# A change to a kernel

A Trainium2 kernel in raw Bass. Each change is traced through the code before it is run; then its result is given, and at the end why.

## The inputs

From the reference program:

~~~python
kernel_name = 'mk_seq_preln_d1_jaxref_r8_98e748'
_drawn_inputs = setup_inputs
def setup_inputs(seed: int=0):
    np.random.seed(seed)
    _w = jnp.asarray
    def _L0_attn_setup():
        import jax, jax.numpy as jnp
        import numpy as np
        FEATS = 128
        HEAD = 16
        HEAD_DIM = FEATS // HEAD
        EPS = 1e-12
        def _l2norm(t):
            n = jnp.sqrt(jnp.sum(t * t, axis=-1, keepdims=True))
            return t / jnp.maximum(n, EPS)
        key = jax.random.key(seed)
        ks = jax.random.split(key, 10)
        s = 0.02
        inp = {'x': jax.random.normal(ks[0], (4, 256, FEATS), dtype=jnp.float32), 'Wq': jax.random.normal(ks[1], (FEATS, FEATS), dtype=jnp.float32) * s, 'bq': jnp.zeros((FEATS,), dtype=jnp.float32), 'Wk': jax.random.normal(ks[2], (FEATS, FEATS), dtype=jnp.float32) * s, 'bk': jnp.zeros((FEATS,), dtype=jnp.float32), 'Wv': jax.random.normal(ks[3], (FEATS, FEATS), dtype=jnp.float32) * s, 'bv': jnp.zeros((FEATS,), dtype=jnp.float32), 'Wo': jax.random.normal(ks[4], (FEATS, FEATS), dtype=jnp.float32) * s, 'bo': jnp.zeros((FEATS,), dtype=jnp.float32), 'm': jnp.full((HEAD,), 0.5, dtype=jnp.float32)}
        return inp
    _L0_attn_in = _L0_attn_setup()
    def _L0_ffn_setup():
        import jax, jax.numpy as jnp
        import numpy as np
        B, S, H, E, K = (4, 256, 128, 8, 2)
        F = 4 * H
        key = jax.random.key(seed)
        ks = jax.random.split(key, 6)
        s_h = 1.0 / np.sqrt(H)
        s_f = 1.0 / np.sqrt(F)
        return {'x': jax.random.normal(ks[0], (B, S, H), dtype=jnp.float32), 'Wg': jax.random.uniform(ks[1], (E, H), minval=-s_h, maxval=s_h, dtype=jnp.float32), 'w1': jax.random.uniform(ks[2], (E, H, F), minval=-s_h, maxval=s_h, dtype=jnp.float32), 'b1': jax.random.uniform(ks[3], (E, F), minval=-s_h, maxval=s_h, dtype=jnp.float32), 'w2': jax.random.uniform(ks[4], (E, F, H), minval=-s_f, maxval=s_f, dtype=jnp.float32), 'b2': jax.random.uniform(ks[5], (E, H), minval=-s_f, maxval=s_f, dtype=jnp.float32)}
    _L0_ffn_in = _L0_ffn_setup()
    _d = {'L0_attn_x': _L0_attn_in['x'], 'L0_attn_Wq': _L0_attn_in['Wq'], 'L0_attn_bq': _L0_attn_in['bq'], 'L0_attn_Wk': _L0_attn_in['Wk'], 'L0_attn_bk': _L0_attn_in['bk'], 'L0_attn_Wv': _L0_attn_in['Wv'], 'L0_attn_bv': _L0_attn_in['bv'], 'L0_attn_Wo': _L0_attn_in['Wo'], 'L0_attn_bo': _L0_attn_in['bo'], 'L0_attn_m': _L0_attn_in['m'], 'L0_ffn_Wg': _L0_ffn_in['Wg'], 'L0_ffn_w1': _L0_ffn_in['w1'], 'L0_ffn_b1': _L0_ffn_in['b1'], 'L0_ffn_w2': _L0_ffn_in['w2'], 'L0_ffn_b2': _L0_ffn_in['b2']}
    _x0 = _d['L0_attn_x']
    _d['L0_attn_x'] = jax.random.normal(jax.random.fold_in(jax.random.key(seed), 1), (16, 256, 128), dtype=_x0.dtype)
    del _x0
    return _d
def setup_inputs(seed=0):
    import zlib
    import numpy as np
    out = dict(_drawn_inputs(seed))
    spreads = {'L0_attn_bq': (0.0, 0.597),
     'L0_attn_bk': (0.0, 0.298),
     'L0_attn_bv': (0.0, 0.297),
     'L0_attn_bo': (0.0, 0.1),
     'L0_attn_m': (0.5, 0.6)}
    factors = {'L0_attn_Wk': 3.393, 'L0_attn_Wv': 3.557, 'L0_ffn_b1': 8.0, 'L0_ffn_b2': 6.768}
    for name, (base, spread) in spreads.items():
        noise = np.random.default_rng([zlib.crc32(name.encode()), seed]).standard_normal(out[name].shape)
        drawn = base * np.exp(spread * noise) if base else spread * noise
        out[name] = jnp.asarray(drawn.astype(out[name].dtype))
    for name, factor in factors.items():
        out[name] = (out[name] * factor).astype(out[name].dtype)
    return out
~~~

## The kernel

This version passes the check below. Parts that the changes do not touch are left out, as marked.

~~~python
from contextlib import ExitStack
import numpy as np
import concourse.bass as bass
from concourse import mybir
P = 128
F32 = mybir.dt.float32
F32R = mybir.dt.float32r
BF16 = mybir.dt.bfloat16
I32 = mybir.dt.int32
ALU = mybir.AluOpType
ACT = mybir.ActivationFunctionType
AX = mybir.AxisListType.X
LN_EPS = 1e-5
L2_EPS = 1e-12
def moe_block(nc, x, Wq, bq, Wk, bk, Wv, bv, Wo, bo, m, Wg, w1, b1, w2, b2, out, xs, ys):
    NB, S, D = x.shape
    HEADS = m.shape[0]
    HD = D // HEADS
    E, _, F = w1.shape
    FC = F // P
    K = 2
    T = NB * S
    NT = T // P
    G = 4
    NG = NT // G
    BG = G * P // S
    TB = S // P
    REGION = T + P
    ROW = D + 1
    NS = K * NT + E - 1
    ESH = (E - 1).bit_length()
    U = 8
    NR = (NS + 1) // U
    HALF = U // 2 + 1
    SENT_OUT = K * T
    assert D == P and (NS + 1) % U == 0 and HALF * ESH < 16 and NG % 2 == 0 and NG >= 4 and E == NG
    x_v = x.rearrange("b (u p) f -> p (b u) f", p=P)
    out_v = out.rearrange("b (u p) f -> p (b u) f", p=P)
    ys_v = ys.rearrange("(k t p) f -> p k t f", k=K, p=P)
    with ExitStack() as ctx:
        def sb(name, shape, dt=F32):
            return ctx.enter_context(nc.sbuf_tensor(name, shape, dt))
        def pb(name, shape, dt=F32):
            return ctx.enter_context(nc.psum_tensor(name, shape, dt))
        def sem(name):
            return ctx.enter_context(nc.semaphore(name))
        xin = sb("xin", [P, NT, D])
        x2 = sb("x2", [P, NT, D])
        w1s = sb("w1s", [P, E, F])
        w1h = sb("w1h", [P, E, F], F32R)
        w1l = sb("w1l", [P, E, F], F32R)
        w2s = sb("w2s", [P, E, FC * D])
        w2hl = sb("w2hl", [P, E, FC * 2 * D], F32R)
        w2p = w2hl[:].rearrange("p e (c h d) -> p e c h d", c=FC, h=2)
        b2bc = sb("b2bc", [P, E, D])
        bobc = sb("bobc", [P, D])
        bocol = sb("bocol", [P, 1])
        wqk = sb("wqk", [P, 2 * D])
        wv = sb("wv", [P, D])
        wog = sb("wog", [P, D + E])
        wgrow = sb("wgrow", [E, D])
        wgT = sb("wgT", [P, E])
        bog = sb("bog", [P, G, E])
        brow = sb("brow", [1, 3 * D])
        ring = sb("ring", [P, E * F])
        b1row = ring[0:1, :].rearrange("p (e f) -> p e f", e=E)
        mcol = sb("mcol", [P, 1])
        ident = sb("ident", [P, P])
        headmask = sb("headmask", [P, P])
        negmean = sb("negmean", [P, P])
        onerow = sb("onerow", [1, P])
        tri = sb("tri", [P, P], BF16)
        ones = sb("ones", [P, P], BF16)
        eps = sb("eps", [P, 1])
        warm = sb("warm", [P, 2])
        enum = sb("enum", [P, G, K, E])
        enumi = sb("enumi", [P, G, K, E], I32)
        regbase = sb("regbase", [P, G, E])
        regbasei = sb("regbasei", [P, G, E], I32)
        dest = sb("dest", [P, NT, K], I32)
        sidx = sb("sidx", [1, NS])
        sidxi = sb("sidxi", [1, NS], I32)
        padrow = sb("padrow", [P, ROW])
        stats = sb("stats", [P, 2 * G, 6])
        sv = sb("sv", [P, 2 * G, 2])
        md = sb("md", [P, 2 * G])
        var = sb("var", [P, 2 * G])
        std = sb("std", [P, 2 * G])
        rstd = sb("rstd", [P, 2 * G])
        mms = sb("mms", [P, 2 * G])
        shift = sb("shift", [P, 2 * G])
        stdall = sb("stdall", [P, NT])
        rall = sb("rall", [P, NT])
        xn = sb("xn", [P, 2, G, D])
        xnT = sb("xnT", [P, G, P])
        sq = sb("sq", [P, G * 2 * HEADS, HD])
        n2 = sb("n2", [P, G * 2 * HEADS])
        nrm = sb("nrm", [P, G * 2 * HEADS])
        rn = n2
        qk = sb("qk", [P, 2, G, 2 * D])
        qT = sb("qT", [P, G, P])
        xk = sb("xk", [P, BG * D])
        woT, borep = xk[:, 0:D], xk[:, D:2 * D]
        mt = sb("mt", [P, BG * D])
        gm = sb("gm", [P, BG, D + E])
        row = sb("row", [P, 2, G, K, ROW])
        ux = sb("ux", [P, G, E])
        uxall = sb("uxall", [P, NT, E])
        u = sb("u", [P, G, E])
        best = sb("best", [P, G, E])
        bestall = sb("bestall", [P, NT, E])
        bidx = sb("bidx", [P, G, E], mybir.dt.uint32)
        bidxf = sb("bidxf", [P, G, K])
        sel = sb("sel", [P, 2, G, K, E])
        mask = sb("mask", [P, G, E], BF16)
        msum = sb("msum", [P, E])
        seen = sb("seen", [P, E], BF16)
        pos = sb("pos", [P, G, E])
        spos = sb("spos", [P, G, K, E])
        slot = sb("slot", [P, 2, G, K], I32)
        cnt = sb("cnt", [1, E])
        cnti = sb("cnti", [1, E], I32)
        tilesi = sb("tilesi", [1, E], I32)
# ... lines 124 to 148 left out
        y = ring[:, U * ROW + 2 * F:U * ROW + 2 * F + U * D].rearrange("p (u d) -> p u d", u=U)
        R = 4
        yback = w1s[:].rearrange("p e f -> p (e f)").rearrange("p (r k g d) -> p r k g d", r=R, k=K, g=G)
        psX = pb("psX", [P, 512])
        psQK = pb("psQK", [P, 1024])
        psQ = pb("psQ", [P, 512])
        psKV = pb("psKV", [P, 512])
        psG = pb("psG", [P, 512])
        psO = pb("psO", [P, 1024])
        psXK, psMT = psKV[:, 0:BG * D], psKV[:, BG * D:2 * BG * D]
        psGM = psG[:, 0:BG * (D + E)].rearrange("p (b f) -> p b f", b=BG)
        psPos = psG[:, 320:320 + G * E].rearrange("p (g e) -> p g e", g=G)
        psCnt = psG[0:1, 384:384 + E]
        psUX = psG[:, 352:352 + G * E].rearrange("p (g e) -> p g e", g=G)
        psO4 = psO[:].rearrange("p (a q) -> p a q", a=2)[:, :, 0:2 * (D + E)].rearrange("p a (b f) -> p a b f", b=2)
        psXT = [psX[:, 0:P], psO[:, 512:512 + P]]
        psH = [psQK[:, 0:F], psQK[:, 512:512 + F]]
        psHT = [psQ, psKV]
        psY = [psO[:, 0:2 * D], psG[:, 0:2 * D]]
        s_xin = [sem(f"s_xin{i}") for i in range(3)]
        s_wa = sem("s_wa")
        s_wb = sem("s_wb")
        s_w2 = sem("s_w2")
        s_b2 = sem("s_b2")
        s_zero = sem("s_zero")
        s_const = sem("s_const")
        s_iota = sem("s_iota")
        s_cf = sem("s_cf")
        s_ea = sem("s_ea")
        s_eb = sem("s_eb")
        s_hm = sem("s_hm")
        s_pw = sem("s_pw")
        s_w = sem("s_w")
        s_ws = sem("s_ws")
        s_bo = sem("s_bo")
        s_w2h = sem("s_w2h")
        s_w2l = sem("s_w2l")
        s_st = sem("s_st")
        s_st2 = sem("s_st2")
        s_half = sem("s_half")
        s_var = sem("s_var")
        s_std = sem("s_std")
        s_rstd = sem("s_rstd")
        s_shift = sem("s_shift")
        s_xn = sem("s_xn")
        s_psX = sem("s_psX")
        s_xnT = sem("s_xnT")
        s_psQK = sem("s_psQK")
        s_sq = sem("s_sq")
        s_n2r = sem("s_n2r")
        s_n2 = sem("s_n2")
        s_nrm = sem("s_nrm")
        s_rn = sem("s_rn")
        s_qk = sem("s_qk")
        s_psQ = sem("s_psQ")
        s_psXK = sem("s_psXK")
        s_qT = sem("s_qT")
        s_xk = sem("s_xk")
        s_psMT = sem("s_psMT")
        s_mt = sem("s_mt")
        s_psGM = sem("s_psGM")
        s_gm = sem("s_gm")
        s_psO = sem("s_psO")
        s_xb = sem("s_xb")
        s_x2 = sem("s_x2")
        s_psU = sem("s_psU")
        s_ux = sem("s_ux")
        s_u2 = sem("s_u2")
        s_u = sem("s_u")
        s_best = sem("s_best")
        s_bidx = sem("s_bidx")
        s_bf = sem("s_bf")
        s_sel = sem("s_sel")
        s_mask = sem("s_mask")
        s_msum = sem("s_msum")
        s_row = sem("s_row")
        s_free = sem("s_free")
        s_psW = sem("s_psW")
        s_w1 = sem("s_w1")
        s_w1h = sem("s_w1h")
        s_w1l = sem("s_w1l")
        s_psPos = sem("s_psPos")
        s_seen = sem("s_seen")
        s_pos = sem("s_pos")
        s_sp = sem("s_sp")
        s_slot = sem("s_slot")
        s_scat = [sem(f"s_scat{i}") for i in range(2)]
        s_cnt = sem("s_cnt")
        s_tb = sem("s_tb")
        s_ptab = sem("s_ptab")
        s_tab = sem("s_tab")
        s_pad = sem("s_pad")
        s_pad2 = sem("s_pad2")
        s_dt = sem("s_dt")
        s_dlog = sem("s_dlog")
        s_elog = sem("s_elog")
        s_gt = sem("s_gt")
        s_gate = sem("s_gate")
        s_xt = [sem(f"s_xt{i}") for i in range(U)]
        s_psXT = sem("s_psXT")
        s_xTh = sem("s_xTh")
        s_xTl = sem("s_xTl")
        s_psH = sem("s_psH")
        s_h = sem("s_h")
        s_psHT = sem("s_psHT")
        s_hTh = sem("s_hTh")
        s_hTl = sem("s_hTl")
        s_psY = sem("s_psY")
        s_yl = sem("s_yl")
        s_y = sem("s_y")
        s_back = [sem(f"s_back{i}") for i in range(U)]
        s_yb = [sem(f"s_yb{i}") for i in range(R)]
        s_o0 = sem("s_o0")
        s_o1 = sem("s_o1")
        s_o = sem("s_o")
        s_out = sem("s_out")
        block = ctx.enter_context(nc.Block())
        def after(eng, s, v):
            if not isinstance(v, int) or v > 0:
                eng.wait_ge(s, v)
        STEPS = range(-2, NG + 6)
        def group(g):
            return 0 <= g < NG
        def norm(n):
            a, b = group(n + 2), group(n - 1)
            return (0 if a else G, 2 * G if b else G, n + 3) if a or b else None
        def run_slots(one, eng, packed=False):
            def round(s0, i):
                e = []
                if packed:
                    v = eng.value_load(epack[0:1, bass.ds(i, 1)], min_val=0, max_val=(E ** HALF - 1) * (1 + 2 ** 16))
                    e = [(v >> (j // HALF * 16 + j % HALF * ESH)) & (E - 1) for j in range(U + 2)]
                for b in range(U):
                    if not (isinstance(s0, int) and s0 + b >= NS):
                        one(s0 + b, b, i, e)
            for i in range(NR):
                round(i * U, i)
        def pads(eng, experts, s):
            eng.wait_ge(s_ptab, 1)
            at = [eng.value_load(ptab[0:1, e:e + 1], min_val=0, max_val=E * REGION - P) for e in experts]
            for r in at:
                eng.dma_start(xs[bass.ds(r, P), :], padrow[:]).then_inc(s, 16)
        def tiles_of(t, g):
            return t[:, bass.ds(g * G, G)]
        @block.sync
        def _(sp):
            def vector(v):
                return v.rearrange("(a f) -> a f", a=1)
            sp.dma_start(xin[:, 0:G, :], x_v[:, 0:G, :]).then_inc(s_xin[0], 16)
            sp.dma_start(wgrow[:], Wg).then_inc(s_ea, 16)
            sp.dma_start(wqk[:, 0:D], Wq).then_inc(s_wa, 16)
            sp.dma_start(wqk[:, D:2 * D], Wk).then_inc(s_wa, 16)
            sp.dma_start(brow[0:1, 0:D], vector(bq)).then_inc(s_ea, 16)
            sp.dma_start(brow[0:1, D:2 * D], vector(bk)).then_inc(s_ea, 16)
            sp.dma_start(wog[:, 0:D], Wo).then_inc(s_ea, 16)
            sp.dma_start(brow[0:1, 2 * D:3 * D], vector(bv)).then_inc(s_ea, 16)
            sp.dma_start(wv[:], Wv).then_inc(s_wa, 16)
            sp.dma_start(bocol[:], bo.rearrange("(f a) -> f a", a=1)).then_inc(s_bo, 16)
            sp.dma_start(bobc[:], bo.partition_broadcast(P)).then_inc(s_bo, 16)
            sp.dma_start(xin[:, G:2 * G, :], x_v[:, G:2 * G, :]).then_inc(s_xin[1], 16)
            sp.wait_ge(s_ea, 16 * 5)
            sp.wait_ge(s_wa, 16 * 3)
            sp.wait_ge(s_bo, 16 * 2)
            sp.dma_start(xin[:, 2 * G:NT, :], x_v[:, 2 * G:NT, :]).then_inc(s_xin[2], 16)
            sp.dma_start(b1row[:], b1.rearrange("e f -> (e f)").rearrange("(a e f) -> a e f", a=1, e=E)).then_inc(s_wb, 16)
            sp.dma_start(w1s[:], w1.rearrange("e d f -> d e f")).then_inc(s_wb, 16)
            sp.dma_start(w2s[:].rearrange("p e (c d) -> p e c d", c=FC),
                         w2.rearrange("e (c p) d -> p e c d", p=P)).then_inc(s_w2, 16)
            sp.dma_start(b2bc[:], b2.partition_broadcast(P)).then_inc(s_b2, 16)
            sp.wait_ge(s_zero, 2)
            sp.dma_start(xs[E * REGION:E * REGION + P, :], padrow[:]).then_inc(s_pad, 16)
            sp.sem_inc(s_free, 2)
            for n in range(NG - 2):
                sp.wait_ge(s_scat[n % 2], (n // 2 + 1) * (16 * G * K))
                sp.sem_inc(s_free, 1)
            pads(sp, range(E // 2), s_pad)
            def region_row(s):
                return sp.value_load(rtab[0:1, bass.ds(s, 1)], min_val=0, max_val=E * REGION)
            sp.wait_ge(s_tab, 1)
            first = [region_row(s) for s in range(2)]
            sp.wait_ge(s_pad, 16 * (E // 2 + 1))
            sp.wait_ge(s_pad2, 16 * (E - E // 2))
            sp.wait_ge(s_w1, E)
            for p in range(2):
                sp.wait_ge(s_scat[p], NG // 2 * 16 * G * K)
            def load(s, b, i, e):
                after(sp, s_back[b], 16 * i)
                r = first[s] if s < len(first) else region_row(s)
                sp.dma_start(xt[:, b, :], xs[bass.ds(r, P), :]).then_inc(s_xt[b], 16)
            run_slots(load, sp)
            for b in range(U):
                sp.wait_ge(s_back[b], 16 * ((NS - 1 - b) // U + 1))
            for c in range(NG):
                if c >= R:
                    sp.wait_ge(s_o, c - R + 1)
                for k in range(K):
                    sp.dma_start(yback[:, c % R, k], ys_v[:, k, c * G:(c + 1) * G, :]).then_inc(s_yb[c % R], 16)
            sp.wait_ge(s_out, 16 * NG)
        @block.gpsimd
        def _(pool):
            pool.memset(ident[:], 0.0)
            pool.memset(negmean[:], -1.0 / D)
            pool.memset(onerow[:], 1.0 / D)
            pool.memset(eps[:], LN_EPS)
            pool.memset(headmask[:], 1.0)
            pool.memset(tri[:], 1.0)
            pool.memset(padrow[:], 0.0)
            pool.memset(ones[:], 1.0)
            pool.memset(onee[:], 1.0)
            pool.memset(etabf[:], 0.0)
            for j in range(HALF):
                pool.memset(powers[0:1, j:j + 1], float(E ** j))
            pool.memset(seen[:], 0.0).then_inc(s_zero, 1)
            pool.wait_ge(s_zero, 1)
            pool.affine_select(out=ident[:], in_=ident[:], compare_op=ALU.not_equal, fill=1.0, base=0,
                               pattern=[[-1, P]], channel_multiplier=1)
            pool.affine_select(out=tri[:], in_=tri[:], compare_op=ALU.is_ge, fill=0.0, base=-1,
                               pattern=[[1, P]], channel_multiplier=-1)
            hm = headmask[:].rearrange("p (h d) -> p h d", h=HEADS)
            pool.affine_select(out=hm, in_=hm, compare_op=ALU.is_ge, fill=0.0, base=0,
                               pattern=[[-HD, HEADS], [0, HD]], channel_multiplier=1).then_inc(s_const, 1)
            pool.wait_ge(s_const, 1)
            pool.affine_select(out=hm, in_=hm, compare_op=ALU.is_ge, fill=0.0, base=HD - 1,
                               pattern=[[HD, HEADS], [0, HD]], channel_multiplier=-1).then_inc(s_const, 1)
            pool.iota(padrow[:, D:ROW].bitcast(I32), pattern=[[0, 1]], base=SENT_OUT,
                      channel_multiplier=0).then_inc(s_zero, 1)
            pool.iota(enumi[:], pattern=[[0, G], [0, K], [1, E]], base=0, channel_multiplier=0)
            pool.iota(regbasei[:], pattern=[[0, G], [REGION, E]], base=0, channel_multiplier=0)
            pool.iota(dest[:], pattern=[[P, NT], [T, K]], base=0, channel_multiplier=1)
            pool.iota(sidxi[:], pattern=[[1, NS]], base=0, channel_multiplier=0).then_inc(s_iota, 1)
            pool.wait_ge(s_bo, 32)
            for c in range(3):
                pool.wait_ge(s_xin[c], 16)
                n = G if c < 2 else NT - 2 * G
                t0 = c * G
                for q in range(t0, t0 + n, G):
                    pool.tensor_tensor(x2[:, q:q + G, :], xin[:, q:q + G, :],
                                       bobc[:].unsqueeze(1).to_broadcast([P, G, D]), ALU.add).then_inc(s_xb, 1)
            xs_bound = pool.to_reg(E * REGION - 1)
            ys_bound = pool.to_reg(K * T - 1)
            for g in range(NG):
                p = g % 2
                pool.wait_ge(s_slot, g + 1)
                pool.wait_ge(s_row, g + 1)
                for j in range(G):
                    for k in range(K):
                        pool.indirect_dma_start(
                            out=xs, out_offset=bass.IndirectOffsetOnAxis(ap=slot[:, p, j, k:k + 1], axis=0),
                            in_=row[:, p, j, k, :], in_offset=None,
                            bounds_check=xs_bound, oob_is_err=False).then_inc(s_scat[p], 16)
            def put(s, b, i, e):
                pool.wait_ge(s_y, s + 1)
                pool.indirect_dma_start(
                    out=ys, out_offset=bass.IndirectOffsetOnAxis(ap=xt[:, b, D:ROW].bitcast(I32), axis=0),
                    in_=y[:, b, :], in_offset=None,
                    bounds_check=ys_bound, oob_is_err=False).then_inc(s_back[b], 16)
            run_slots(put, pool)
        @block.tensor
        def _(pe):
            def centred(dst, src, bias):
                mm = pe.matmul(dst, negmean[:], src, start=True, stop=bias is None)
                if bias is not None:
                    mm = pe.matmul(dst, onerow[:], bias, start=False, stop=True)
                return mm
            pe.wait_ge(s_zero, 2)
            pe.wait_ge(s_const, 2)
            pe.wait_ge(s_ea, 16 * 5)
            pe.transpose(psQ[:, 0:E], wgrow[:], ident[0:E, 0:E]).then_inc(s_pw, 1)
            pe.transpose(psX[:, 0:D], wog[:, 0:D], ident[:]).then_inc(s_pw, 1)
            pe.wait_ge(s_wa, 16 * 3)
            centred(psQK[:, 0:2 * D], wqk[:], brow[0:1, 0:2 * D]).then_inc(s_pw, 1)
            centred(psO[:, 0:D], wv[:], brow[0:1, 2 * D:3 * D]).then_inc(s_pw, 1)
            pe.wait_ge(s_ws, 1)
            centred(psG[:, 0:E], wgT[:], None).then_inc(s_pw, 1)
            pe.wait_ge(s_w, 3)
            pe.wait_ge(s_ws, 3)
            pe.matmul(psKV[:, 0:E], woT[:], wgT[:], start=True, stop=True)
            pe.matmul(psKV[:, E:2 * E], borep[:], wgT[:], start=True, stop=True).then_inc(s_pw, 1)
            def turn_x(g):
                if group(g):
                    after(pe, s_qT, g - 1)
                    if g == 0:
                        pe.wait_ge(s_ws, 2)
                    pe.wait_ge(s_xn, g + 1)
                    for j in range(G):
                        mm = pe.transpose(psX[:, j * P:(j + 1) * P], xn[:, g % 2, j, :], ident[:])
                    mm.then_inc(s_psX, 1)
            def project(g):
                if group(g):
                    pe.wait_ge(s_xnT, g + 1)
                    if g == 0:
                        pe.wait_ge(s_w, 3)
                    after(pe, s_qk, g)
                    for j in range(G):
                        mm = pe.matmul(psQK[:, j * 2 * D:(j + 1) * 2 * D], xnT[:, j, :], wqk[:], start=True, stop=True)
                    mm.then_inc(s_psQK, 1)
            def share_of_x(g):
                if group(g):
                    pe.wait_ge(s_xnT, g + 1)
                    after(pe, s_gm, g)
                    after(pe, s_pos, g - 1)
                    for j in range(G):
                        mm = pe.matmul(psUX[:, j, :], xnT[:, j, :], wgT[:], start=True, stop=True)
                    mm.then_inc(s_psU, 1)
            def keys_of_x(g):
                if group(g):
                    pe.wait_ge(s_qk, g + 1)
                    after(pe, s_mt, g)
                    for b in range(BG):
                        for t in range(TB):
                            mm = pe.matmul(psXK[:, b * D:(b + 1) * D], xn[:, g % 2, b * TB + t, :],
                                           qk[:, g % 2, b * TB + t, D:2 * D], start=t == 0, stop=t == TB - 1)
                    mm.then_inc(s_psXK, 1)
            def turn_q(g):
                if group(g):
                    pe.wait_ge(s_qk, g + 1)
                    after(pe, s_qT, g)
                    pe.wait_ge(s_xnT, min(g + 2, NG))
                    for j in range(G):
                        mm = pe.transpose(psX[:, j * P:(j + 1) * P], qk[:, g % 2, j, 0:D], ident[:])
                    mm.then_inc(s_psQ, 1)
            def values(g):
                if group(g):
                    pe.wait_ge(s_xk, g + 1)
                    pe.matmul(psMT, wv[:], xk[:], start=True, stop=True).then_inc(s_psMT, 1)
            def out_weights(g):
                if group(g):
                    pe.wait_ge(s_mt, g + 1)
                    pe.wait_ge(s_ux, g + 1)
                    for b in range(BG):
                        mm = pe.matmul(psGM[:, b, :], mt[:, b * D:(b + 1) * D], wog[:], start=True, stop=True)
                    mm.then_inc(s_psGM, 1)
            def attend(g):
                if group(g):
                    pe.wait_ge(s_qT, g + 1)
                    pe.wait_ge(s_gm, g + 1)
                    after(pe, s_x2, g)
                    for j in range(G):
                        mm = pe.matmul(psO4[:, j // 2, j % 2, :], qT[:, j, :], gm[:, j // TB, :], start=True, stop=True)
                    mm.then_inc(s_psO, 1)
            def places(g):
                if group(g):
                    pe.wait_ge(s_mask, g + 1)
                    after(pe, s_seen, g)
                    after(pe, s_pos, g)
                    pe.wait_ge(s_gm, min(g + 2, NG))
                    pe.matmul(psPos, tri[:], mask[:], start=True, stop=False)
                    for j in range(G - 1):
                        pe.matmul(psPos[:, j + 1:G, :], ones[:], mask[:, j:j + 1, :].to_broadcast([P, G - 1 - j, E]),
                                  start=False, stop=False)
                    pe.matmul(psPos, ones[:], seen[:].unsqueeze(1).to_broadcast([P, G, E]),
                              start=False, stop=True).then_inc(s_psPos, 1)
            def centre_w1(e):
                if 0 <= e < E:
                    pe.wait_ge(s_wb, 32)
                    after(pe, s_w1, e)
                    centred(psQ[:], w1s[:, e, :], b1row[0:1, e, :]).then_inc(s_psW, 1)
            def count():
                pe.wait_ge(s_seen, NG)
                pe.wait_ge(s_pos, NG)
                pe.matmul(psCnt, ones[:, 0:1], seen[:], start=True, stop=True).then_inc(s_cnt, 1)
            for n in STEPS:
                centre_w1(n - 2)
                out_weights(n - 1)
                turn_x(n + 1)
                places(n - 2)
                if n - 2 == NG - 1:
                    count()
                attend(n - 1)
                share_of_x(n)
                keys_of_x(n)
                project(n + 1)
                turn_q(n)
                values(n)
            pe.wait_ge(s_tab, 1)
            pe.wait_ge(s_w1h, E)
            pe.wait_ge(s_w1l, E)
            pe.wait_ge(s_w2l, E)
            def turn_in(s, b, i):
                q = b % 2
                pe.wait_ge(s_xt[b], (i + 1) * 16)
                after(pe, s_xTl, s - 1)
                pe.transpose(psXT[q], xt[:, b, 0:D], ident[:]).then_inc(s_psXT, 1)
            def up(s, b, e):
                q = b % 2
                pe.wait_ge(s_xTl, s + 1)
                after(pe, s_h, s - 1)
                pe.matmul(psH[q], xTh[:, q, :], w1h[:, bass.ds(e, 1), :], start=True, stop=False)
                pe.matmul(psH[q], xTh[:, q, :], w1l[:, bass.ds(e, 1), :], start=False, stop=False)
                pe.matmul(psH[q], xTl[:, q, :], w1h[:, bass.ds(e, 1), :], start=False, stop=True).then_inc(s_psH, 1)
            def turn_h(s, b):
                q = b % 2
                pe.wait_ge(s_h, s + 1)
                after(pe, s_hTl, s - 1)
                for c in range(FC):
                    mm = pe.transpose(psHT[q][:, c * P:(c + 1) * P], h[:, q, c * P:(c + 1) * P], ident[:])
                mm.then_inc(s_psHT, 1)
            def down(s, b, e):
                q = b % 2
                pe.wait_ge(s_hTl, s + 1)
                after(pe, s_y, s - 1)
                for c in range(FC):
                    at, w = slice(c * P, (c + 1) * P), c * 2 * D
                    pe.matmul(psY[q], hTh[:, q, at], w2hl[:, bass.ds(e, 1), w:w + 2 * D], start=c == 0, stop=False)
                for c in range(FC):
                    at, w = slice(c * P, (c + 1) * P), c * 2 * D
                    mm = pe.matmul(psY[q][:, 0:D], hTl[:, q, at], w2hl[:, bass.ds(e, 1), w:w + D],
                                   start=False, stop=c == FC - 1)
                mm.then_inc(s_psY, 1)
            turn_in(0, 0, 0)
            turn_in(1, 1, 0)
            def one(s, b, i, e):
                static = isinstance(s, int)
                if static and s == 0:
                    up(0, 0, e[1])
                if not (static and s + 2 >= NS):
                    turn_in(s + 2, (b + 2) % U, i + (b + 2) // U)
                if not (static and s + 1 >= NS):
                    up(s + 1, (b + 1) % U, e[b + 2])
                turn_h(s, b)
                if not (static and s == 0):
                    down(s - 1, (b - 1) % U, e[b])
                if static and s == NS - 1:
                    down(s, b, e[b + 1])
            run_slots(one, pe, True)
        @block.scalar
        def _(act):
            act.dma_start(mcol[:], m.rearrange("(h a) -> h a", a=1).to_broadcast([HEADS, HD])).then_inc(s_hm, 16)
            act.wait_ge(s_hm, 16)
            act.activation(mcol[:], mcol[:], ACT.Exp, scale=-1.0).then_inc(s_eb, 1)
            act.wait_ge(s_eb, 3)
            act.activation(mcol[:], mcol[:], ACT.Exp, scale=-float(np.log(S))).then_inc(s_eb, 1)
            def rows(g):
                if group(g):
                    act.wait_ge(s_free, g + 1)
                    act.wait_ge(s_shift, norm(g + 1)[2])
                    for j in range(G):
                        a = act.activation(row[:, g % 2, j, :, 0:D], tiles_of(x2, g)[:, j:j + 1, :].to_broadcast([P, K, D]),
                                           ACT.Identity, bias=shift[:, G + j:G + j + 1], scale=rstd[:, G + j:G + j + 1])
                    a.then_inc(s_row, 1)
            def turned_x(g):
                if group(g):
                    act.wait_ge(s_psX, g + 1)
                    after(act, s_psU, g)
                    act.copy(xnT[:], psX[:].rearrange("p (g t) -> p g t", g=G)).then_inc(s_xnT, 1)
            def deviation(n):
                if norm(n):
                    lo, hi, m = norm(n)
                    act.wait_ge(s_var, m)
                    act.activation(std[:, lo:hi], var[:, lo:hi], ACT.Sqrt, bias=eps[:, 0:1], scale=1.0 / D).then_inc(s_std, 1)
            def squares(g):
                if group(g):
                    act.wait_ge(s_psQK, g + 1)
                    after(act, s_n2r, g)
                    act.activation(sq[:].rearrange("p a d -> p (a d)"), psQK[:], ACT.Square).then_inc(s_sq, 1)
            def keys(g):
                if group(g):
                    act.wait_ge(s_psXK, g + 1)
                    act.copy(xk[:], psXK).then_inc(s_xk, 1)
            def normalised(g):
                if group(g):
                    act.wait_ge(s_shift, norm(g - 2)[2])
                    for j in range(G):
                        a = act.activation(xn[:, g % 2, j, :], tiles_of(xin, g)[:, j, :], ACT.Identity,
                                           bias=shift[:, j:j + 1], scale=rstd[:, j:j + 1])
                    a.then_inc(s_xn, 1)
            def turned_q(g):
                if group(g):
                    act.wait_ge(s_psQ, g + 1)
                    act.copy(qT[:], psX[:].rearrange("p (g t) -> p g t", g=G)).then_inc(s_qT, 1)
            def norms(g):
                if group(g):
                    act.wait_ge(s_n2, g + 1)
                    act.activation(nrm[:], n2[:], ACT.Sqrt).then_inc(s_nrm, 1)
            def out_weights(g):
                if group(g):
                    act.wait_ge(s_psGM, g + 1)
                    act.copy(gm[:], psGM).then_inc(s_gm, 1)
            def high_w1(e):
                if 0 <= e < E:
                    act.wait_ge(s_w1, e + 1)
                    act.copy(w1h[:, e, :], w1s[:, e, :]).then_inc(s_w1h, 1)
            def high_w2(e):
                if 0 <= e < E:
                    act.wait_ge(s_w2, 16)
                    act.copy(w2p[:, e, :, 0, :], w2s[:, e, :].rearrange("p (c d) -> p c d", c=FC)).then_inc(s_w2h, 1)
# ... lines 635 to 650 left out
            def turned_in(s, b):
                act.wait_ge(s_psXT, s + 1)
                after(act, s_psH, s - 1)
                act.copy(xTh[:, b % 2, :], psXT[b % 2]).then_inc(s_xTh, 1)
            def high(s, b):
                act.wait_ge(s_psHT, s + 1)
                after(act, s_psY, s - 1)
                act.copy(hTh[:, b % 2], psHT[b % 2][:]).then_inc(s_hTh, 1)
            turned_in(0, 0)
            turned_in(1, 1)
            def one(s, b, i, e):
                act.wait_ge(s_psH, s + 1)
                after(act, s_psHT, s - 1)
                act.activation(h[:, b % 2, :], psH[b % 2], ACT.Gelu).then_inc(s_h, 1)
                if not (isinstance(s, int) and s + 2 >= NS):
                    turned_in(s + 2, b)
                high(s, b)
            run_slots(one, act)
            act.wait_ge(s_gate, 1)
            for c in range(NG):
                act.wait_ge(s_yb[c % R], (c // R + 1) * 16 * K)
                for j in range(G):
# ... lines 673 to 675 left out
                if c >= 1:
                    act.wait_ge(s_o, c)
                    act.dma_start(out_v[:, (c - 1) * G:c * G, :], x2[:, (c - 1) * G:c * G, :]).then_inc(s_out, 16)
            act.wait_ge(s_o, NG)
            act.dma_start(out_v[:, NT - G:NT, :], x2[:, NT - G:NT, :]).then_inc(s_out, 16)
        @block.vector
        def _(dve):
# ... lines 683 to 691 left out
            def weights():
                dve.wait_ge(s_pw, 1)
                dve.tensor_copy(wgT[:], psQ[:, 0:E]).then_inc(s_ws, 1)
                dve.wait_ge(s_pw, 2)
                dve.tensor_copy(woT[:], psX[:, 0:D]).then_inc(s_ws, 1)
                dve.wait_ge(s_bo, 32)
                dve.tensor_copy(borep[:], bocol[:].to_broadcast([P, P])).then_inc(s_ws, 1)
                dve.wait_ge(s_pw, 3)
                dve.tensor_tensor(wqk[:], psQK[:, 0:2 * D], wqk[:], ALU.add).then_inc(s_w, 1)
# ... lines 701 to 705 left out
                dve.tensor_copy(wog[:, D:D + E], psKV[:, 0:E]).then_inc(s_ws, 1)
                dve.tensor_copy(bog[:], psKV[:, E:2 * E].unsqueeze(1).to_broadcast([P, G, E])).then_inc(s_ws, 1)
                dve.wait_ge(s_eb, 4)
                dve.wait_ge(s_const, 2)
# ... lines 710 to 712 left out
            def stats_of_x(g):
                if group(g):
                    dve.wait_ge(s_xin[min(g, 2)], 16)
                    for j in range(G):
                        b = dve.bn_stats(stats[:, j, :], tiles_of(xin, g)[:, j, :])
                    b.then_inc(s_st, 1)
            def stats_of_x2(g):
                if group(g):
                    dve.wait_ge(s_x2, g + 1)
                    for j in range(G):
                        b = dve.bn_stats(stats[:, G + j, :], tiles_of(x2, g)[:, j, :])
                    b.then_inc(s_st2, 1)
            def moments(n):
                if norm(n):
                    lo, hi, m = norm(n)
                    after(dve, s_st, min(n + 3, NG))
                    after(dve, s_st2, n)
                    dve.tensor_tensor(sv[:, lo:hi], stats[:, lo:hi, 1:3], stats[:, lo:hi, 4:6], ALU.add)
                    dve.tensor_tensor(md[:, lo:hi], stats[:, lo:hi, 1], stats[:, lo:hi, 4], ALU.subtract).then_inc(s_half, 1)
            def squared(n):
                if norm(n):
                    lo, hi, m = norm(n)
                    dve.wait_ge(s_half, 2 * m - 1)
                    dve.tensor_tensor(md[:, lo:hi], md[:, lo:hi], md[:, lo:hi], ALU.mult).then_inc(s_half, 1)
            def variance(n):
                if norm(n):
                    lo, hi, m = norm(n)
                    dve.wait_ge(s_half, 2 * m)
                    dve.scalar_tensor_tensor(out=var[:, lo:hi], in0=md[:, lo:hi], scalar=D / 4.0, in1=sv[:, lo:hi, 1],
                                             op0=ALU.mult, op1=ALU.add).then_inc(s_var, 1)
# ... lines 743 to 756 left out
            def sums_of_squares(g):
                if group(g):
                    dve.wait_ge(s_sq, g + 1)
                    dve.tensor_reduce(n2[:], sq[:], AX, ALU.add).then_inc(s_n2r, 1)
            def bounded(g):
                if group(g):
                    dve.wait_ge(s_n2r, g + 1)
                    dve.tensor_scalar(n2[:], n2[:], L2_EPS * L2_EPS, None, ALU.max).then_inc(s_n2, 1)
            def inverse_norms(g):
                if group(g):
                    dve.wait_ge(s_nrm, g + 1)
                    dve.reciprocal(rn[:], nrm[:]).then_inc(s_rn, 1)
            def unit_qk(g):
                if group(g):
                    dve.wait_ge(s_rn, g + 1)
                    dve.tensor_tensor(qk[:, g % 2].rearrange("p g (h d) -> p (g h) d", d=HD),
                                      psQK[:].rearrange("p (a d) -> p a d", d=HD),
                                      rn[:].unsqueeze(2).to_broadcast([P, G * 2 * HEADS, HD]), ALU.mult).then_inc(s_qk, 1)
            def heads(g):
                if group(g):
                    dve.wait_ge(s_psMT, g + 1)
                    dve.tensor_tensor(mt[:].rearrange("p (b f) -> p b f", b=BG),
                                      psMT.rearrange("p (b f) -> p b f", b=BG),
                                      headmask[:].unsqueeze(1).to_broadcast([P, BG, D]), ALU.mult).then_inc(s_mt, 1)
            def share_of_x(g):
                if group(g):
                    dve.wait_ge(s_psU, g + 1)
                    dve.tensor_tensor(ux[:], psUX, tiles_of(stdall, g).unsqueeze(2).to_broadcast([P, G, E]),
                                      ALU.mult).then_inc(s_ux, 1)
            def share_and_bias(g):
                if group(g):
                    dve.wait_ge(s_ux, g + 1)
                    dve.tensor_tensor(tiles_of(uxall, g), ux[:], bog[:], ALU.add).then_inc(s_u2, 1)
            def attended(g):
                if group(g):
                    dve.wait_ge(s_psO, g + 1)
                    dve.wait_ge(s_u2, g + 1)
                    dve.tensor_tensor(u[:].rearrange("p (a b) e -> p a b e", a=2), psO4[:, :, :, D:D + E],
                                      tiles_of(uxall, g).rearrange("p (a b) e -> p a b e", a=2), ALU.add).then_inc(s_u, 1)
                    dve.wait_ge(s_xb, g + 1)
                    x2g = tiles_of(x2, g).rearrange("p (a b) d -> p a b d", a=2)
                    dve.tensor_tensor(x2g, psO4[:, :, :, 0:D], x2g, ALU.add).then_inc(s_x2, 1)
            def largest(g):
                if group(g):
                    dve.wait_ge(s_u, g + 1)
                    for j in range(G):
                        b = dve.max(best[:, j, :], u[:, j, :])
                    b.then_inc(s_best, 1)
            def where_largest(g):
                if group(g):
                    dve.wait_ge(s_best, g + 1)
                    for j in range(G):
                        b = dve.max_index(bidx[:, j, :], best[:, j, :], u[:, j, :])
                    b.then_inc(s_bidx, 1)
                    dve.tensor_copy(tiles_of(bestall, g), best[:])
            def as_float(g):
                if group(g):
                    dve.wait_ge(s_bidx, g + 1)
                    dve.tensor_copy(bidxf[:], bidx[:, :, 0:K]).then_inc(s_bf, 1)
            def chosen(g):
                if group(g):
                    dve.wait_ge(s_bf, g + 1)
                    dve.tensor_tensor(sel[:, g % 2], enum[:], bidxf[:].unsqueeze(3).to_broadcast([P, G, K, E]),
                                      ALU.is_equal).then_inc(s_sel, 1)
            def either(g):
                if group(g):
                    dve.wait_ge(s_sel, g + 1)
                    dve.tensor_tensor(mask[:], sel[:, g % 2, :, 0, :], sel[:, g % 2, :, 1, :], ALU.add).then_inc(s_mask, 1)
            def places(g):
                if group(g):
# ... lines 827 to 829 left out
                    dve.wait_ge(s_pos, g + 1)
                    dve.tensor_tensor(spos[:], sel[:, g % 2], pos[:].unsqueeze(2).to_broadcast([P, G, K, E]),
                                      ALU.mult).then_inc(s_sp, 1)
                    dve.wait_ge(s_msum, g + 1)
# ... lines 834 to 840 left out
            def centred_w1(e):
                if 0 <= e < E:
                    dve.wait_ge(s_psW, e + 1)
                    dve.tensor_tensor(w1s[:, e, :], psQ[:], w1s[:, e, :], ALU.add).then_inc(s_w1, 1)
            def low_w1(e):
                if 0 <= e < E:
                    dve.wait_ge(s_w1h, e + 1)
                    dve.tensor_tensor(w1l[:, e, :], w1s[:, e, :], w1h[:, e, :].bitcast(F32),
                                      ALU.subtract).then_inc(s_w1l, 1)
            def low_w2(e):
                if 0 <= e < E:
                    dve.wait_ge(s_w2h, e + 1)
                    dve.tensor_tensor(w2p[:, e, :, 1, :], w2s[:, e, :].rearrange("p (c d) -> p c d", c=FC),
                                      w2p[:, e, :, 0, :].bitcast(F32), ALU.subtract).then_inc(s_w2l, 1)
            def slot_table():
                links = [0]
                def chain(ins):
                    links[0] += 1
                    ins.then_inc(s_tb, 1)
                    dve.wait_ge(s_tb, links[0])
# ... lines 861 to 866 left out
                chain(dve.tensor_scalar(tinc[:], tiles[:], -float(P), float(REGION), ALU.mult, ALU.add))
                chain(dve.tensor_tensor(past[:], sidx[:].unsqueeze(2).to_broadcast([1, NS, E]),
                                        tend[:].unsqueeze(1).to_broadcast([1, NS, E]), ALU.is_ge))
                dve.tensor_reduce(esum[:], past[:], AX, ALU.add)
                chain(dve.tensor_tensor(pinc[:], past[:], tinc[:].unsqueeze(1).to_broadcast([1, NS, E]), ALU.mult))
                dve.tensor_scalar(etabf[0:1, 1:1 + NS], esum[:], float(E - 1), None, ALU.min)
                chain(dve.tensor_reduce(rsum[:], pinc[:], AX, ALU.add))
                for half in range(2):
                    digits = etabf[0:1, half * HALF:half * HALF + NR * U].rearrange("p (i j) -> p i j", j=U)[:, :, 0:HALF]
                    dve.tensor_tensor(eshift[:, :, half, :], digits,
                                      powers[:].unsqueeze(1).to_broadcast([1, NR, HALF]), ALU.mult)
                chain(dve.scalar_tensor_tensor(out=rsum[:], in0=sidx[:], scalar=float(P), in1=rsum[:],
                                               op0=ALU.mult, op1=ALU.add))
# ... lines 880 to 882 left out
            for n in STEPS:
# ... lines 884 to 907 left out
                where_largest(n - 1)
                if n - 2 == NG - 1:
                    slot_table()
            dve.tensor_tensor(dlog[:], bestall[:], bestall[:, :, 0:1].to_broadcast([P, NT, E]),
                              ALU.subtract).then_inc(s_dt, 1)
            dve.wait_ge(s_dt, 1)
            dve.tensor_tensor(dlog[:], dlog[:], rall[:].unsqueeze(2).to_broadcast([P, NT, E]),
                              ALU.mult).then_inc(s_dlog, 1)
            dve.wait_ge(s_elog, 1)
# ... lines 917 to 921 left out
            def turned_in(s, b):
                dve.wait_ge(s_xTh, s + 1)
                dve.tensor_tensor(xTl[:, b % 2, :], psXT[b % 2], xTh[:, b % 2, :].bitcast(F32),
                                  ALU.subtract).then_inc(s_xTl, 1)
            def low(s, b):
                dve.wait_ge(s_hTh, s + 1)
                dve.tensor_tensor(hTl[:, b % 2], psHT[b % 2][:], hTh[:, b % 2].bitcast(F32),
                                  ALU.subtract).then_inc(s_hTl, 1)
            def result(s, b, i, e):
                dve.wait_ge(s_psY, s + 1)
                after(dve, s_back[b], 16 * i)
                dve.tensor_tensor(y[:, b:b + 1, :], psY[b % 2][:, D:2 * D].unsqueeze(1), b2bc[:, bass.ds(e, 1), :],
                                  ALU.add).then_inc(s_yl, 1)
            def result_high(s, b):
                dve.wait_ge(s_yl, s + 1)
                dve.tensor_tensor(y[:, b, :], psY[b % 2][:, 0:D], y[:, b, :], ALU.add).then_inc(s_y, 1)
# ... lines 938 to 941 left out
            def one(s, b, i, e):
                static = isinstance(s, int)
                if not (static and s + 2 >= NS):
                    turned_in(s + 2, b)
                if not (static and s < 2):
                    result_high(s - 2, (b - 2) % U)
                low(s, b)
                if not (static and s == 0):
                    result(s - 1, (b - 1) % U, i if b else i - 1, e[b])
                if static and s == NS - 1:
                    result_high(s - 1, (b - 1) % U)
                    result(s, b, i, e[b + 1])
                    result_high(s, b)
            run_slots(one, dve, True)
            for c in range(NG):
                dve.wait_ge(s_yb[c % R], (c // R + 1) * 16 * K)
                for j in range(G):
# ... lines 959 to 967 left out
NAMES = ["x", "Wq", "bq", "Wk", "bk", "Wv", "bv", "Wo", "bo", "m"]
FFN = ["Wg", "w1", "b1", "w2", "b2"]
def kernel(**inputs):
    import concourse.bacc as bacc
    from concourse.bass_utils import run_bass_kernel_spmd
    nc = bacc.Bacc("TRN2", target_bir_lowering=False, num_devices=1)
    arrays, args = {}, []
    for name in [f"L0_attn_{n}" for n in NAMES] + [f"L0_ffn_{n}" for n in FFN]:
        a = np.ascontiguousarray(inputs[name])
        arrays[f"in_{name}"] = a
        args.append(nc.dram_tensor(f"in_{name}", a.shape, mybir.dt.from_np(a.dtype), kind="ExternalInput").ap())
    nb, s, d = inputs["L0_attn_x"].shape
    e = inputs["L0_ffn_w1"].shape[0]
    args.append(nc.dram_tensor("out", (nb, s, d), F32, kind="ExternalOutput").ap())
    args.append(nc.dram_tensor("xs", (e * (nb * s + P) + P, d + 1), F32).ap())
    args.append(nc.dram_tensor("ys", (2 * nb * s, d), F32).ap())
# ... lines 984 to 987 left out
~~~

## The check

Each version is built for the chip and then run in the instruction-level simulator with its race detector on. The run must end, and the outputs must be finite and agree with the reference within bounds. A version can fail by a data race, a semaphore race, a deadlock, NaN or inf, wrong values, a read of memory that it has not written, or a refusal by the build. The simulator fills memory that was never written with NaN and refuses most reads of bytes that still belong to an earlier tile.

## Change 1, to the kernel above

~~~diff
--- before.py
+++ after.py
@@ -524,6 +524,9 @@
             pe.wait_ge(s_w1h, E)
             pe.wait_ge(s_w1l, E)
             pe.wait_ge(s_w2l, E)
+            pe.wait_ge(s_scat[1], NG // 2 * 16 * G * K - 16 * 3)
+            for _ in range(18):
+                pe.matmul(psQ[:], ones[:], ones[:].unsqueeze(1).to_broadcast([P, G, P]), start=True, stop=True)
             def turn_in(s, b, i):
                 q = b % 2
                 pe.wait_ge(s_xt[b], (i + 1) * 16)
~~~

### Trace

1. The diff has one hunk, in the tensor-engine block after `pe.wait_ge(s_w2l, E)` and before `turn_in`.
   - It adds `pe.wait_ge(s_scat[1], NG // 2 * 16 * G * K - 16 * 3)`, a new wait on a DMA semaphore.
   - It adds 18 matmuls into `psQ[:]` (one bank) with `ones[:]` as stationary operand and a broadcast of `ones` as moving operand. They carry no increment.

2. Sizes: x is (16, 256, 128), so T = 4096, NT = 32, G = 4, NG = 8, K = 2, E = 8, F = 512. The full count of `s_scat[1]` is 4 * 16 * 8 = 512, and the new wait asks for 464.

3. Are the operands legal? `ones` is BF16 [128, 128], and `places` already uses `ones[:]` as a stationary operand. The moving view is [128, 4, 128], which is 512 columns with a zero step. `places` feeds `mask[:, j:j + 1, :].to_broadcast(...)` the same way. The output is 512 fp32, 2 KiB, exactly one bank. The 2-D output against a 3-D moving view resembles `psH[q]` with `w1h[:, bass.ds(e, 1), :]`. Element counts agree at 512, so nothing printed refuses it.

4. Is `ones` written first? `pool.memset(ones[:], 1.0)` precedes the memset of `seen` that increments `s_zero`, and PE waited for `s_zero` 2 at its start. No printed line writes it again.

5. Does overwriting `psQ` race with an earlier reader? The last earlier PE writes are `centre_w1(7)`, read by DVE in `centred_w1`, which then increments `s_w1`. `high_w1(7)` on ScalarE waits `s_w1` 8 and then increments `s_w1h`. PE has waited `s_w1h` >= 8 before the new matmuls, so all eight reads have ended. The early `wgT` read of `psQ` precedes those on DVE.

6. Does it disturb a later user? `psHT[0]` is `psQ`; `turn_h(0, 0)` transposes into it later on the same PE queue, and matmuls complete in program order. ScalarE and DVE read it only after `s_psHT`. Each new matmul has `start=True`, and the fp32 transposes overwrite all four column blocks before a read. The ones-products, value 128, are never consumed.

7. Can the wait hang? The scatters need `s_slot`, `s_row` and `s_free`. Those rest on PE work from `STEPS`, all of it earlier on the PE queue. 464 is below 512, so the count is reached; no cycle appears.

8. Which increments meet 464? The producer is `pool.indirect_dma_start(...).then_inc(s_scat[p], 16)`, with g = 1, 3, 5, 7 on `s_scat[1]`. Each group issues 4 * 2 = 8 DMAs, 128 counts.
   - First trip, g = 1: 0 to 128. Middle trip, g = 5: 256 to 384.
   - Last trip, g = 7: 384 to 512.
   Before g = 7 can issue, `rows(7)` needs `s_free` >= 8. SP supplies 2 first and one per n in 0..5; n = 5 waits `s_scat[1]` >= 384. So 384 is settled before the last eight leave.

9. 464 - 384 = 80, which is five of those eight. Is it fixed which five? Nothing waits between the eight issues in the `for j` and `for k` loops. The Trainium skill's DMA page says that a DMA's 16 engines finish independently, that data from two DMAs on one queue is not ordered, and that when DMAs in flight share a semaphore a wait for part of the sum can pass on increments from later ones. So 80 can be made of many mixes of the eight DMAs, even partial ones. The wait can be met by different increments.

10. Does the printed code elsewhere use such partial counts? SP waits on `s_scat[p]` at 128, 256, 384 for the parity and at 512, each the whole sum of what may have been issued. `s_ea` 80, `s_wa` 48, `s_bo` 32, `s_pad` 80 and `s_yb` multiples of 32 are also whole sums. The new wait is the only printed one that lands inside a batch of concurrent DMAs.

11. Does the lack of a data consumer excuse it? The matmuls touch no scattered row, and SP's own wait for 512 still guards the loads from `xs`. Values therefore stay right. The ambiguity lies in the semaphore itself and is present on every schedule.

12. Weighing: memory ordering, values, legality and progress all close. What remains is the 464 threshold inside eight unordered increments on `s_scat[1]`, which the race detector is expected to report as a semaphore race. The residual chance of passing is that the simulator treats one queue's completions as ordered.

Verdict before the run: it fails with a semaphore race (chance of passing: 17 in 100).

### Result

The version failed with a semaphore race.

~~~text
SemaphoreRace: PE (I-1985) waits for semaphore $170 s_scat1 >= 464, which can be met by Pool (I-1355) (incremented it to 400), Pool (I-1356) (incremented it to 416), Pool (I-1357) (incremented it to 432), Pool (I-1358) (incremented it to 448), Pool (I-1359) (incremented it to 464) and also by Pool (I-1358) (incremented it to 448), Pool (I-1359) (incremented it to 464), Pool (I-1360) (incremented it to 480), Pool (I-1361) (incremented it to 496), Pool (I-1362) (incremented it to 512): on hardware the wait may pass after either.
~~~

## Trying a fix

Step 9 found this fault. The message's 464 is 384 plus any five of the eight scatters I-1355 to I-1362 of g = 7. The repair must ask for a whole sum: 512, the nearest one, keeps the matmuls at the scatters' tail, before `turn_in`.

~~~diff
--- before.py
+++ after.py
@@ -525,5 +525,5 @@
             pe.wait_ge(s_w1l, E)
             pe.wait_ge(s_w2l, E)
-            pe.wait_ge(s_scat[1], NG // 2 * 16 * G * K - 16 * 3)
+            pe.wait_ge(s_scat[1], NG // 2 * 16 * G * K)
             for _ in range(18):
                 pe.matmul(psQ[:], ones[:], ones[:].unsqueeze(1).to_broadcast([P, G, P]), start=True, stop=True)
~~~

At 512 every increment of `s_scat[1]` is counted, so no other set can meet the wait. It cannot hang, because the scatters need only PE work that stands earlier on the queue, and SP waits for the same count. The matmuls now start after the last scatter of that parity. A hidden fault at `psQ` is the remaining risk, and steps 5 and 6 make it small. Chance of passing: 95 in 100.

The patched version passed the check.

The run confirms that waiting for 512 removes the semaphore race and hangs nothing in the simulator; the patched version was not run on a chip. The argument that it cannot hang rests partly on left-out lines, among them the one that increments `s_slot`. The patch orders more than needed: the matmuls read no scattered row, yet can no longer overlap the scatters still in flight at 464, and which scatters those are is not fixed. "must ask for a whole sum: 512" is too strong: a separate semaphore for part of the batch could keep that overlap.

## Why change 1 failed

When a wait asks for more than the count already settled and the increments are all of one size, as here, an increment that it did not count is safe only when it is ordered after the wait or after the increments counted. The scatters of one group are not ordered among themselves, as the Trainium skill's DMA page bears out, and none of them is ordered after the new wait. Before the change, SP's waits asked for whole sums, and `s_free` held group 7 back. By the code, a chip would lose nothing; only the checker objects.

The trace in hindsight. Step 9 decided it, resting on step 8's finding that 384 has landed before group 7 issues. The two sets in the message match that count. The result settles step 12's residual doubt, whether the simulator treats completions on one queue as ordered: it does not for these DMAs. The patched version keeps the same 18 matmuls, so the operand check of step 3 and the `psQ` reuse of steps 5 and 6 held in the simulator; that settles nothing about the chip.

To carry over. When a wait stands on a semaphore that increments without an order among themselves share, as DMAs in flight do, subtract the count already settled and ask whether the rest is the whole batch. If it is only part, and the increments left out are ordered neither after the wait nor after those counted, ask for a whole sum, order the rest, or give the counted ones their own semaphore.
